# A change to a kernel

A Trainium2 kernel in Tile for eight cores. Each change is traced through the code before it is run; then its result is given, and at the end why.

## The inputs

From the reference program:

~~~python
kernel_name = 'mk_seq_preln_d1_jaxref_r4_ef20d3'
~~~

The reference program's inputs, by name, type and shape, before any split over the cores:

~~~text
L0_attn_x: bfloat16 [8, 1024, 256]
L0_attn_in_proj_w: bfloat16 [1024, 256]
L0_attn_conv_w: bfloat16 [512, 1, 4]
L0_attn_x_proj_w: bfloat16 [96, 512]
L0_attn_dt_proj_w: bfloat16 [512, 64]
L0_attn_dt_proj_b: bfloat16 [512]
L0_attn_A_log: bfloat16 [512, 16]
L0_attn_D: bfloat16 [512]
L0_attn_out_proj_w: bfloat16 [256, 512]
L0_ffn_Ws1: bfloat16 [256, 128]
L0_ffn_Ws2: bfloat16 [128, 256]
L0_ffn_W1: bfloat16 [8, 256, 128]
L0_ffn_W2: bfloat16 [8, 128, 256]
L0_ffn_Wr: bfloat16 [256, 8]
~~~

## The kernel

This version passes the check below.

~~~python
import concourse.bass as bass
from concourse import mybir
from concourse.libnrt import PhysicalAddress, get_dma_mask_from_physical, logical_to_physical_core_id
from concourse.masks import make_identity
BF = mybir.dt.bfloat16
F32 = mybir.dt.float32
AF = mybir.ActivationFunctionType
OP = mybir.AluOpType
CHUNKS = [256, 512, 256]
L, DM, ED, NS, R, K, NE, FF = 1024, 256, 512, 16, 64, 4, 8, 128
NI = ED // 128
GROUPS = [list(range(8))]
def input_shard_spec():
    return {"L0_attn_x": (("core_a", "core_b", "hbm"), None, None)}
def kernel(tc, ins, outs):
    nc = tc.nc
    out = outs[0]
    PS = bass.MemoryType.PSUM
    with (
        tc.tile_pool(name="const", bufs=1) as cp,
        tc.tile_pool(name="pre", bufs=2) as pp,
        tc.tile_pool(name="scan", bufs=4) as sp,
        tc.tile_pool(name="post", bufs=2) as qp,
        tc.tile_pool(name="dram", bufs=2, space=bass.MemoryType.DRAM) as dp,
        tc.tile_pool(name="psb", bufs=2, space=PS) as psb,
        tc.tile_pool(name="psy", bufs=1, space=PS) as psy,
        tc.tile_pool(name="psw", bufs=3, space=PS) as psw,
    ):
        x = ins["L0_attn_x"]
        xs = cp.tile([128, 8, DM], BF, name="xs")
        def load_x(c):
            nc.sync.dma_start(
                out=xs[:, 2 * c : 2 * c + 2, :],
                in_=x[0, 256 * c : 256 * c + 256, :].rearrange("(j p) d -> p j d", p=128),
            )
        win = cp.tile([128, 2, NI, DM], BF, name="win")
        wsrc = ins["L0_attn_in_proj_w"].rearrange("(h p i) d -> p h i d", h=2, p=128)
        convw = cp.tile([128, NI, K], BF, name="convw")
        xw = cp.tile([96, ED], BF, name="xw")
        dtw = cp.tile([128, NI, R], BF, name="dtw")
        alog = cp.tile([128, NI, NS], BF, name="alog")
        dtb_b = cp.tile([128, NI], BF, name="dtb_b")
        dsk = cp.tile([128, NI], BF, name="dsk")
        wo = cp.tile([128, 2, ED], BF, name="wo")
        w1 = cp.tile([128, 2, NE + 1, FF], BF, name="w1")
        w2 = cp.tile([128, NE + 1, DM], BF, name="w2")
        wr = cp.tile([128, 2, NE], BF, name="wr")
        ident = cp.tile([128, 128], BF, name="ident")
        mhalf = cp.tile([128, 1], F32, name="mhalf")
        sel = cp.tile([NE, NE, 128], BF, name="sel")
        wk = cp.tile([128, 2, K, NI, 128], BF, name="wk")
        wz = cp.tile([128, 2, NI, 128], BF, name="wz")
        xwT = cp.tile([128, NI, 96], BF, name="xwT")
        dtwT = cp.tile([R, NI, 128], BF, name="dtwT")
        aneg = cp.tile([128, NI, NS], F32, name="aneg")
        dtb = cp.tile([128, NI], F32, name="dtb")
        diagD = cp.tile([128, NI, 128], BF, name="diagD")
        xnT = cp.tile([128, 2, 3 + L], BF, name="xnT")
        hlast = cp.tile([128, NI, NS], BF, name="hlast")
        woT = cp.tile([128, NI, DM], BF, name="woT")
        def ln_stats(src, NT, pool, tag):
            st = pool.tile([128, NT, nc.vector.BN_STATS_DIM], F32, name="st" + tag)
            mv = pool.tile([128, NT, 2], F32, name="mv" + tag)
            for j in range(NT):
                nc.vector.bn_stats(st[:, j, :], src[:, j, :])
                nc.vector.bn_aggr(mv[:, j, :], st[:, j, :])
            rs = pool.tile([128, NT], F32, name="rs" + tag)
            nc.vector.tensor_scalar_add(rs[:], mv[:, :, 1], 1.0e-5)
            nc.gpsimd.tensor_tensor(out=rs[:], in0=rs[:], in1=mhalf[:].to_broadcast([128, NT]), op=OP.pow)
            return mv, rs
        def ln_apply(src, NT, dst, mv, rs):
            for j in range(NT):
                nc.vector.tensor_scalar(
                    out=dst[:, j, :], in0=src[:, j, :], scalar1=mv[:, j, 0:1], scalar2=rs[:, j : j + 1],
                    op0=OP.subtract, op1=OP.mult,
                )
        def norm_transpose(xn, NT):
            ps = psw.tile([128, 2, NT * 128], BF, name="w")
            for a in range(2):
                for j in range(NT):
                    nc.tensor.transpose(ps[:, a, j * 128 : j * 128 + 128], xn[:, j, a * 128 : a * 128 + 128], ident[:])
            return ps
        def diag_vector(dst, src, n):
            nc.vector.tensor_tensor(
                out=dst, in0=ident[:].unsqueeze(1).to_broadcast([128, n, 128]),
                in1=src.unsqueeze(2).to_broadcast([128, n, 128]), op=OP.mult,
            )
        def diag_pool(dst, src, n):
            nc.gpsimd.affine_select(
                dst, src.unsqueeze(2).to_broadcast([128, n, 128]),
                pattern=[[0, n], [1, 128]], compare_op=OP.is_equal, fill=0.0, base=0, channel_multiplier=-1,
            )
        def silu2(dst, ps):
            th = pp.tile([128, ps.shape[1]], F32, name="th")
            nc.scalar.activation(th[:], ps[:], AF.Tanh, scale=0.5)
            nc.vector.scalar_tensor_tensor(out=dst, in0=th[:], scalar=1.0, in1=ps[:], op0=OP.add, op1=OP.mult)
        def conv(s, i):
            t0, T = s["t0"], s["T"]
            ps = psw.tile([128, T], F32, name="w")
            for q in range(2 * K):
                a, k = q // K, q % K
                nc.tensor.matmul(
                    ps[:], lhsT=wk[:, a, k, i, :], rhs=xnT[:, a, t0 + k : t0 + k + T],
                    start=(q == 0), stop=(q == 2 * K - 1),
                )
            return ps
        def zproj(s, i):
            t0, T = s["t0"], s["T"]
            ps = psw.tile([128, T], F32, name="w")
            for a in range(2):
                nc.tensor.matmul(ps[:], lhsT=wz[:, a, i, :], rhs=xnT[:, a, 3 + t0 : 3 + t0 + T], start=(a == 0), stop=(a == 1))
            return ps
        def xproj(s):
            T, NT, xc = s["T"], s["NT"], s["xc"]
            pd = psw.tile([96, T], F32, name="w")
            for i in range(NI):
                nc.tensor.matmul(pd[:], lhsT=xwT[:, i, :], rhs=xc[:, i, :], start=(i == 0), stop=(i == NI - 1))
            pb = psw.tile([128, NT, NS], F32, name="w")
            for j in range(NT):
                for i in range(NI):
                    nc.tensor.matmul(
                        pb[:, j, :], lhsT=xc[:, i, j * 128 : j * 128 + 128], rhs=xwT[:, i, R : R + NS],
                        start=(i == 0), stop=(i == NI - 1),
                    )
            return pd, pb
        def c_rows(s, dbc):
            T = s["T"]
            cdr = dp.tile([NS, T], BF, name="cdr")
            nc.sync.dma_start(out=cdr[:], in_=dbc[80:96, :])
            cbc = s["cbc"] = pp.tile([128, NS, T], BF, name="cbc", tag=f"cbc{T}", bufs=1)
            nc.sync.dma_start(out=cbc[:], in_=cdr[:].flatten().partition_broadcast(128))
        def soft(s, i, dbc):
            pt = psw.tile([128, s["T"]], F32, name="w")
            nc.tensor.matmul(pt[:], lhsT=dtwT[:, i, :], rhs=dbc[0:R, :], start=True, stop=True)
            nc.scalar.activation(s["delta"][:, i, :], pt[:], AF.Softplus, bias=dtb[:, i : i + 1])
        def dx_transpose(s, j, dx):
            px = psw.tile([128, NI, 128], BF, name="w")
            for i in range(NI):
                nc.tensor.transpose(px[:, i, :], dx[:, i, j * 128 : j * 128 + 128], ident[:])
            return px
        def tiles(s):
            T, NT = s["T"], s["T"] // 128
            s["NT"], s["j0"] = NT, s["t0"] // 128
            s["xc"] = pp.tile([128, NI, T], BF, name="xc", tag=f"xc{T}", bufs=1)
            s["delta"] = pp.tile([128, NI, T], F32, name="delta", tag=f"delta{T}", bufs=1)
            s["diagb"] = pp.tile([128, NT, NS, 128], BF, name="diagb", tag=f"diagb{T}", bufs=1)
            s["dxT"] = pp.tile([128, NT, NI, 128], BF, name="dxT", tag=f"dxT{T}", bufs=1)
            s["a0"] = None
        def startup(s, nxt):
            T, NT = s["T"], s["T"] // 128
            load_x(0)
            nc.scalar.dma_start(out=win[:, 0], in_=wsrc[:, 0])
            nc.sync.dma_start(out=convw[:], in_=ins["L0_attn_conv_w"].rearrange("(p i) o k -> p i (o k)", p=128))
            nc.vector.memset(mhalf[:], -0.5)
            warm = pp.tile([128, 1], F32, name="warm")
            nc.scalar.activation(warm[:], mhalf[:], AF.Exp)
            make_identity(nc, ident[:])
            pw = psw.tile([128, 128], F32, name="w")
            for _ in range(24):
                nc.tensor.matmul(pw[:], lhsT=ident[:], rhs=ident[:], start=True, stop=True)
            nc.scalar.dma_start(out=win[:, 1], in_=wsrc[:, 1])
            nc.sync.dma_start(out=xw[:], in_=ins["L0_attn_x_proj_w"][:, :])
            nc.sync.dma_start(out=dtw[:], in_=ins["L0_attn_dt_proj_w"].rearrange("(p i) r -> p i r", p=128))
            load_x(1)
            load_x(2)
            nc.vector.memset(xnT[:, :, 0:3], 0.0)
            dg = [pp.tile([128, K, 128], BF, name="dg", bufs=4) for i in range(NI)]
            st0 = ln_stats(xs[:, 0:NT, :], NT, pp, "")
            diag_pool(dg[0][:], convw[:, 0, :], K)
            diag_vector(dg[1][:], convw[:, 1, :], K)
            diag_pool(dg[2][:], convw[:, 2, :], K)
            diag_vector(dg[3][:], convw[:, 3, :], K)
            nc.gpsimd.dma_start(out=alog[:], in_=ins["L0_attn_A_log"].rearrange("(p i) n -> p i n", p=128))
            nc.gpsimd.dma_start(out=dtb_b[:], in_=ins["L0_attn_dt_proj_b"].rearrange("(p i) -> p i", p=128))
            nc.gpsimd.dma_start(out=dsk[:], in_=ins["L0_attn_D"].rearrange("(p i) -> p i", p=128))
            xn = pp.tile([128, NT, DM], BF, name="xn")
            ln_apply(xs[:, 0:NT, :], NT, xn, *st0)
            def tap_weights(i):
                ps = psb.tile([128, 2, K, 128], F32, name="b")
                for a in range(2):
                    nc.tensor.matmul(ps[:, a], lhsT=win[:, 0, i, a * 128 : a * 128 + 128], rhs=dg[i][:], start=True, stop=True)
                (nc.scalar.copy if i == 0 else nc.vector.tensor_copy)(wk[:, 0, :, i, :], ps[:, 0])
                nc.scalar.copy(wk[:, 1, :, i, :], ps[:, 1])
            tap_weights(0)
            tap_weights(1)
            ps = norm_transpose(xn, NT)
            nc.vector.tensor_copy(xnT[:, :, 3 : 3 + T], ps[:])
            tap_weights(2)
            pc = [conv(s, 0)]
            tap_weights(3)
            pc.append(conv(s, 1))
            ps = psw.tile([128, NI, 96], BF, name="w")
            for i in range(NI):
                nc.tensor.transpose(ps[:, i, :], xw[:, i::NI], ident[0:96, 0:96])
            silu2(s["xc"][:, 0, :], pc[0])
            nc.vector.tensor_scalar_mul(xwT[:], ps[:], 0.5)
            silu2(s["xc"][:, 1, :], pc[1])
            pc.append(conv(s, 2))
            ps = psw.tile([R, NI, 128], BF, name="w")
            for i in range(NI):
                nc.tensor.transpose(ps[:, i, :], dtw[:, i, :], ident[:])
            nc.vector.tensor_copy(dtwT[:], ps[:])
            stA = ln_stats(xs[:, 2:4, :], 2, pp, "")
            silu2(s["xc"][:, 2, :], pc[2])
            pc.append(conv(s, 3))
            nc.vector.tensor_copy(dtb[:], dtb_b[:])
            xnA = pp.tile([128, 2, DM], BF, name="xn")
            ln_apply(xs[:, 2:4, :], 2, xnA, *stA)
            silu2(s["xc"][:, 3, :], pc[3])
            ps = psb.tile([128, 2, NI, 128], F32, name="b")
            for a in range(2):
                for i in range(NI):
                    nc.tensor.matmul(ps[:, a, i, :], lhsT=win[:, 1, i, a * 128 : a * 128 + 128], rhs=ident[:], start=True, stop=True)
            pd, pb = xproj(s)
            nc.scalar.activation(aneg[:], alog[:], AF.Exp)
            nc.scalar.copy(wz[:, 0], ps[:, 0])
            dbc = pp.tile([96, T], BF, name="dbc")
            nc.vector.tensor_copy(dbc[:], pd[:])
            bt = pp.tile([128, NT, NS], BF, name="bt")
            nc.vector.tensor_copy(bt[:], pb[:])
            c_rows(s, dbc)
            for i in range(NI):
                soft(s, i, dbc)
            nc.vector.tensor_scalar_mul(aneg[:], aneg[:], -1.0)
            diagb, dxT, delta = s["diagb"], s["dxT"], s["delta"]
            diag_vector(diagb[:, 1, 0:4, :], bt[:, 1, 0:4], 4)
            for n in (0, 4):
                diag_pool(diagb[:, 0, n : n + 4, :], bt[:, 0, n : n + 4], 4)
            dx = pp.tile([128, NI, T], BF, name="dx", bufs=1)
            for i in range(NI):
                nc.vector.tensor_tensor(out=dx[:, i, :], in0=delta[:, i, :], in1=s["xc"][:, i, :], op=OP.mult)
            nc.vector.memset(delta[:, :, 0:1], 1.0e30)
            for j in range(NT):
                px = dx_transpose(s, j, dx)
                nc.vector.tensor_copy(dxT[:, j], px[:])
            s["ready"] = True
            diag_vector(diagb[:, 1, 4:8, :], bt[:, 1, 4:8], 4)
            diag_pool(diagb[:, 0, 8:16, :], bt[:, 0, 8:16], 8)
            diag_pool(diagb[:, 1, 8:16, :], bt[:, 1, 8:16], 8)
            nxt["norms"] = [(xnA, 2)]
            unit_decay(units[0])
            unit_input(units[0])
            nc.scalar.copy(wz[:, 1], ps[:, 1])
            unit_decay(units[1])
        def rest_loads():
            load_x(3)
            nc.sync.dma_start(out=wo[:], in_=ins["L0_attn_out_proj_w"].rearrange("(a p) e -> p a e", p=128))
            w1src = ins["L0_ffn_W1"].rearrange("e (a p) f -> p a e f", p=128)
            for a in range(2):
                nc.sync.dma_start(out=w1[:, a, 0:NE, :], in_=w1src[:, a])
            nc.sync.dma_start(out=w1[:, :, NE, :], in_=ins["L0_ffn_Ws1"].rearrange("(a p) f -> p a f", p=128))
            nc.sync.dma_start(out=w2[:, 0:NE, :], in_=ins["L0_ffn_W2"].rearrange("e f d -> f e d"))
            nc.sync.dma_start(out=w2[:, NE, :], in_=ins["L0_ffn_Ws2"][:, :])
            nc.sync.dma_start(out=wr[:], in_=ins["L0_ffn_Wr"].rearrange("(a p) e -> p a e", p=128))
        def later_weights():
            ps = psw.tile([128, NI, DM], BF, name="w")
            for i in range(NI):
                for a in range(2):
                    nc.tensor.transpose(ps[:, i, a * 128 : a * 128 + 128], wo[:, a, i::NI], ident[:])
            yield
            nc.scalar.activation(woT[:], ps[:], AF.Copy, scale=0.25)
            nc.gpsimd.tensor_copy(sel[:], ident[0:NE, 0:NE].unsqueeze(2).to_broadcast([NE, NE, 128]))
            yield
        def norm1(t0):
            j0 = t0 // 128
            xn = pp.tile([128, 2, DM], BF, name="xn")
            st = ln_stats(xs[:, j0 : j0 + 2, :], 2, pp, "")
            yield
            ln_apply(xs[:, j0 : j0 + 2, :], 2, xn, *st)
            yield
            yield from norm1_end(xn, t0)
        def norm1_end(xn, t0):
            ps = norm_transpose(xn, 2)
            nc.vector.tensor_copy(xnT[:, :, 3 + t0 : 3 + t0 + 256], ps[:])
            yield
        def pre(s):
            T = s["T"]
            tiles(s)
            NT, xc, delta, dxT, diagb = s["NT"], s["xc"], s["delta"], s["dxT"], s["diagb"]
            ps = None
            for i in range(NI):
                if ps is not None:
                    silu2(xc[:, i - 1, :], ps)
                ps = conv(s, i)
                yield
            silu2(xc[:, NI - 1, :], ps)
            yield
            pd, pb = xproj(s)
            yield
            dbc = pp.tile([96, T], BF, name="dbc")
            nc.scalar.copy(dbc[:], pd[:])
            bt = pp.tile([128, NT, NS], BF, name="bt")
            nc.scalar.copy(bt[:], pb[:])
            c_rows(s, dbc)
            yield
            dx = pp.tile([128, NI, T], BF, name="dx", bufs=1)
            for i in range(NI):
                soft(s, i, dbc)
                nc.gpsimd.tensor_tensor(out=dx[:, i, :], in0=delta[:, i, :], in1=xc[:, i, :], op=OP.mult)
            yield
            dfirst = pp.tile([128, NI], F32, name="dfirst")
            nc.gpsimd.tensor_copy(dfirst[:], delta[:, :, 0])
            nc.gpsimd.memset(delta[:, :, 0:1], 1.0e30)
            HN = NS // 2
            for nh in range(2):
                for j in range(NT):
                    n = slice(nh * HN, nh * HN + HN)
                    diag_pool(diagb[:, j, n, :], bt[:, j, n], HN)
            a0 = pp.tile([128, NI, NS], F32, name="a0")
            for i in range(NI):
                nc.scalar.activation(a0[:, i, :], aneg[:, i, :], AF.Exp, scale=dfirst[:, i : i + 1])
            yield
            for j in range(0, NT, 2):
                px = [dx_transpose(s, j + q, dx) for q in range(2)]
                yield
                for q in range(2):
                    nc.scalar.copy(dxT[:, j + q], px[q][:])
            s["a0"] = a0
            s["ready"] = True
            yield
        def gate(s):
            T = s["T"]
            zs = s["zs"] = pp.tile([128, NI, T], BF, name="zs", tag=f"zs{T}", bufs=1)
            ps = None
            for i in range(NI + 1):
                if ps is not None:
                    silu2(zs[:, i - 1, :], ps)
                if i < NI:
                    ps = zproj(s, i)
                yield
        def unit_decay(u):
            s, i, g = u["s"], u["i"], u["g"]
            T, NG = s["T"], 1024 // s["T"]
            a = u["a"] = sp.tile([128, NG, T], F32, name="a")
            for n in range(NG):
                nc.scalar.activation(a[:, n, :], s["delta"][:, i, :], AF.Exp, scale=aneg[:, i, g * NG + n : g * NG + n + 1])
        def unit_input(u):
            s, i, g = u["s"], u["i"], u["g"]
            T, NT, NG = s["T"], s["NT"], 1024 // s["T"]
            carries = s["a0"] is not None
            if carries and g == 0:
                cy = s["cy"] = sp.tile([128, NS], BF, name="cy")
                nc.gpsimd.tensor_tensor(out=cy[:], in0=s["a0"][:, i, :], in1=hlast[:, i, :], op=OP.mult)
            b = u["b"] = psb.tile([128, NG, T], F32, name="b")
            NB = 512 // T
            for bk in range(NG // NB):
                ns = slice(bk * NB, bk * NB + NB)
                nn = slice(g * NG + bk * NB, g * NG + bk * NB + NB)
                for j in range(NT):
                    nc.tensor.matmul(
                        b[:, ns, j * 128 : j * 128 + 128], lhsT=s["dxT"][:, j, i, :], rhs=s["diagb"][:, j, nn, :],
                        start=(j == 0), stop=(j == NT - 1) and not carries, skip_group_check=True,
                    )
                if carries:
                    nc.tensor.matmul(b[:, ns, 0], lhsT=ident[:], rhs=s["cy"][:, nn], start=False, stop=True, skip_group_check=True)
        def unit_scan(u):
            s, i, g = u["s"], u["i"], u["g"]
            T, NG = s["T"], 1024 // s["T"]
            n0 = g * NG
            h = sp.tile([128, NG, T], BF, name="h", bufs=3)
            nc.vector.tensor_tensor_scan(
                out=h[:].rearrange("p n t -> p (n t)"), data0=u["a"][:].rearrange("p n t -> p (n t)"),
                data1=u["b"][:].rearrange("p n t -> p (n t)"), initial=0.0, op0=OP.mult, op1=OP.add,
            )
            hc = u["hc"] = sp.tile([128, NG, T], BF, name="hc")
            eng = nc.vector if u["k"] + 1 == len(units) else nc.gpsimd
            eng.tensor_tensor(out=hc[:], in0=h[:], in1=s["cbc"][:, n0 : n0 + NG, :], op=OP.mult)
            if s["c"] + 1 < nch:
                nc.gpsimd.tensor_copy(hlast[:, i, n0 : n0 + NG], h[:, :, T - 1])
        def unit_sum(u):
            s, i, g = u["s"], u["i"], u["g"]
            T, NG = s["T"], 1024 // s["T"]
            n0 = g * NG
            if g == 0:
                s["y"] = psy.tile([128, T], F32, name="y")
                nc.tensor.matmul(s["y"][:], lhsT=diagD[:, i, :], rhs=s["xc"][:, i, :], start=True, stop=False)
            y = s["y"]
            for n in range(NG):
                nc.tensor.matmul(y[:], lhsT=ident[:], rhs=u["hc"][:, n, :], start=False, stop=(n0 + n == NS - 1))
            if n0 + NG == NS:
                if i == 0:
                    s["yg"] = pp.tile([128, NI, T], BF, name="yg", tag=f"yg{T}", bufs=1)
                nc.vector.tensor_tensor(out=s["yg"][:, i, :], in0=y[:], in1=s["zs"][:, i, :], op=OP.mult)
        def mix(s, j):
            ps = psw.tile([128, DM], F32, name="w")
            nc.tensor.matmul(ps[:], lhsT=ident[:], rhs=xs[:, s["j0"] + j, :], start=True, stop=False)
            for i in range(NI):
                nc.tensor.matmul(ps[:], lhsT=s["yg"][:, i, j * 128 : j * 128 + 128], rhs=woT[:, i, :], start=False, stop=(i == NI - 1))
            return ps
        def logits(s, xT):
            NT = s["NT"]
            ps = psw.tile([128, NT, NE], F32, name="w")
            for j in range(NT):
                for a in range(2):
                    nc.tensor.matmul(ps[:, j, :], lhsT=xT[:, a, j * 128 : j * 128 + 128], rhs=wr[:, a, :], start=(a == 0), stop=(a == 1))
            return ps
        def gap(s, ps):
            NT = s["NT"]
            lg = qp.tile([128, NT, NE], F32, name="lg")
            nc.vector.tensor_copy(lg[:], ps[:])
            mx = qp.tile([128, NT, 8], F32, name="mx")
            for j in range(NT):
                nc.vector.max(mx[:, j, :], lg[:, j, :])
            pr = qp.tile([128, NT], F32, name="pr")
            nc.vector.tensor_tensor(out=pr[:], in0=mx[:, :, 1], in1=mx[:, :, 0], op=OP.subtract)
            return lg, mx, pr
        def bias(s, lg, mx, pr):
            NT = s["NT"]
            nc.scalar.activation(pr[:], pr[:], AF.Exp)
            mk = qp.tile([128, NT, NE], F32, name="mk")
            nc.vector.tensor_tensor(out=mk[:], in0=lg[:], in1=mx[:, :, 0:1].to_broadcast([128, NT, NE]), op=OP.is_ge)
            nc.vector.tensor_scalar(out=pr[:], in0=pr[:], scalar1=1.0, scalar2=1.0, op0=OP.add, op1=OP.is_le)
            nc.vector.tensor_tensor(out=mk[:], in0=mk[:], in1=pr[:].unsqueeze(2).to_broadcast([128, NT, NE]), op=OP.mult)
            mb = qp.tile([128, NT, NE], BF, name="mb")
            nc.vector.tensor_scalar(out=mb[:], in0=mk[:], scalar1=1.0, scalar2=1.0e30, op0=OP.subtract, op1=OP.mult)
            return mb
        def bias_transpose(s, mb):
            ps = psw.tile([NE, s["T"]], BF, name="w")
            for j in range(s["NT"]):
                nc.tensor.transpose(ps[:, j * 128 : j * 128 + 128], mb[:, j, :], ident[:])
            return ps
        def up(ps, m, xT):
            for a in range(2):
                nc.tensor.matmul(ps, lhsT=w1[:, a, m, :], rhs=xT[:, a, :], start=(a == 0), stop=(a == 1 and m == NE), skip_group_check=True)
        def masked(ps, m, mT):
            if m < NE:
                nc.tensor.matmul(ps, lhsT=sel[:, m, :], rhs=mT[:], start=False, stop=True, skip_group_check=True)
        def down(j, hT, ps):
            for m in ORDER:
                nc.tensor.matmul(ps[:], lhsT=hT[:, m, j * 128 : j * 128 + 128], rhs=w2[:, m, :], start=(m == ORDER[0]), stop=(m == ORDER[-1]))
        def post(s):
            T, NT = s["T"], s["NT"]
            x1 = qp.tile([128, NT, DM], F32, name="x1", bufs=1)
            ps = None
            for j in range(NT + 1):
                if ps is not None:
                    nc.scalar.copy(x1[:, j - 1, :], ps[:])
                if j < NT:
                    ps = mix(s, j)
                yield
            stt = ln_stats(x1, NT, qp, "2")
            yield
            xn = qp.tile([128, NT, DM], BF, name="xn2", bufs=1)
            ln_apply(x1, NT, xn, *stt)
            yield
            yield
            xT = qp.tile([128, 2, T], BF, name="xT", bufs=1)
            ps = norm_transpose(xn, NT)
            yield
            nc.scalar.copy(xT[:], ps[:])
            yield
            ps = logits(s, xT)
            g = gap(s, ps)
            yield
            yield
            mb = bias(s, *g)
            yield
            ps = bias_transpose(s, mb)
            yield
            mT = qp.tile([NE, T], BF, name="mT")
            nc.scalar.copy(mT[:], ps[:])
            yield
            hT = qp.tile([128, NE + 1, T], BF, name="hT", bufs=1)
            ps = None
            for q in range(len(ORDER) + 1):
                if ps is not None:
                    m = ORDER[q - 1]
                    r = qp.tile([128, T], BF, name="r")
                    nc.scalar.activation(r[:], ps[:], AF.Relu)
                    if m % 2:
                        nc.gpsimd.tensor_tensor(out=hT[:, m, :], in0=r[:], in1=r[:], op=OP.mult)
                    else:
                        nc.vector.tensor_tensor(out=hT[:, m, :], in0=r[:], in1=r[:], op=OP.mult)
                if q < len(ORDER):
                    ps = psw.tile([128, T], F32, name="w")
                    up(ps[:], ORDER[q], xT)
                    masked(ps[:], ORDER[q], mT)
                yield
            fin = qp.tile([128, NT, DM], BF, name="fin", bufs=1)
            for j in range(NT):
                ps = psw.tile([128, DM], F32, name="w")
                down(j, hT, ps)
                nc.vector.tensor_tensor(out=fin[:, j, :], in0=ps[:], in1=x1[:, j, :], op=OP.add)
                yield
            send(s, fin)
            yield
        def last_post(s):
            T, NT = s["T"], s["NT"]
            x1 = qp.tile([128, NT, DM], F32, name="x1", bufs=1)
            ps = [mix(s, j) for j in range(NT)]
            for j in range(NT):
                nc.scalar.copy(x1[:, j, :], ps[j][:])
            stt = ln_stats(x1, NT, qp, "2")
            xn = qp.tile([128, NT, DM], BF, name="xn2", bufs=1)
            ln_apply(x1, NT, xn, *stt)
            xT = qp.tile([128, 2, T], BF, name="xT", bufs=1)
            ps = norm_transpose(xn, NT)
            nc.scalar.copy(xT[:, 0], ps[:, 0])
            nc.vector.tensor_copy(xT[:, 1], ps[:, 1])
            g = gap(s, logits(s, xT))
            pre_act = {NE: psy.tile([128, T], F32, name="y")[:]}
            big = [psb.tile([128, 4, T], F32, name="b") for _ in range(2)]
            for m in range(NE):
                pre_act[m] = big[m // 4][:, m % 4, :]
            for m in ORDER:
                if m == NE:
                    up(pre_act[m], m, xT)
            for q in range(0, NE, 2):
                for a in range(2):
                    for m in (q, q + 1):
                        nc.tensor.matmul(
                            pre_act[m], lhsT=w1[:, a, m, :], rhs=xT[:, a, :], start=(a == 0 and m == q), stop=False, skip_group_check=True
                        )
            mb = bias(s, *g)
            ps = bias_transpose(s, mb)
            mT = qp.tile([NE, T], BF, name="mT")
            nc.vector.tensor_copy(mT[:], ps[:])
            hT = qp.tile([128, NE + 1, T], BF, name="hT", bufs=1)
            for m in ORDER:
                masked(pre_act[m], m, mT)
                r = qp.tile([128, T], F32, name="rl", bufs=4)
                nc.scalar.activation(r[:], pre_act[m], AF.Relu)
                nc.vector.scalar_tensor_tensor(out=hT[:, m, :], in0=pre_act[m], scalar=0.0, in1=r[:], op0=OP.max, op1=OP.mult)
            fin = qp.tile([128, NT, DM], BF, name="fin", bufs=1)
            for j in range(NT):
                ps = psw.tile([128, DM], F32, name="w")
                down(j, hT, ps)
                nc.vector.tensor_tensor(out=fin[:, j, :], in0=ps[:], in1=x1[:, j, :], op=OP.add)
            send(s, fin)
        def send(s, fin):
            c, t0, T, NT = s["c"], s["t0"], s["T"], s["NT"]
            for arm in tc.SwitchCoreId([mybir.EngineType.Pool]):
                rank = arm.logical % 8
                root = arm.logical - rank
                phys = [logical_to_physical_core_id(root + q, arm.node_id_4) for q in range(8)]
                assert phys[rank] == arm.pa.phys
                if rank != 0:
                    pa = PhysicalAddress.from_phys(phys[0], node_id=arm.node_id_4)
                    cc.remote_dma(
                        every[c][rank], fin[:].rearrange("p j d -> p (j d)"), remote_sem=cc.sems[c], pid=pa.pnc, routing_id=pa.rid,
                        dma_engine_mask=get_dma_mask_from_physical(phys[rank], phys[0]),
                    )
            nc.sync.dma_start(out=out[0, t0 : t0 + T, :].rearrange("(j p) d -> p j d", p=128), in_=fin[:])
        def receive(s):
            c, t0, T, NT = s["c"], s["t0"], s["T"], s["NT"]
            ev = every[c]
            for arm in tc.SwitchCoreId([mybir.EngineType.Pool]):
                rank = arm.logical % 8
                root = arm.logical - rank
                phys = [logical_to_physical_core_id(root + q, arm.node_id_4) for q in range(8)]
                if rank == 0:
                    inc = sum(get_dma_mask_from_physical(p, phys[0]).bit_count() for p in phys[1:])
                    if c == 0:
                        cc.wait_entry_barrier(synchronizes=[e[:] for e in every])
                    cc.wait_inc(cc.sems[c], inc, acquire=[ev[:]])
                    for j in range(NT):
                        nc.gpsimd.dma_start(
                            out=out[1:8, t0 + j * 128 : t0 + j * 128 + 128, :], in_=ev[1:8, :, j * DM : j * DM + DM]
                        )
            yield
        ORDER = [NE] + list(range(NE))
        nch = len(CHUNKS)
        t0s = [sum(CHUNKS[:c]) for c in range(nch)]
        every = [dp.tile([8, 128, CHUNKS[c] // 128 * DM], BF, name=f"every{c}", bufs=1) for c in range(nch)]
        st = [dict(c=c, t0=t0s[c], T=CHUNKS[c]) for c in range(nch)]
        units = [
            dict(s=st[c], i=i, g=g) for c in range(nch) for i in range(NI) for g in range(NS * CHUNKS[c] // 1024)
        ]
        for k, u in enumerate(units):
            u["k"] = k
        def chain(*gens):
            for g in gens:
                yield from g
        def sub(c):
            if c == 1:
                yield from norm1_end(st[1]["norms"][0][0], t0s[1])
                yield from norm1(t0s[1] + 256)
            else:
                yield from norm1(t0s[c])
        def dprep():
            diag_pool(diagD[:], dsk[:], NI)
            yield
        def idle(n):
            for _ in range(n):
                yield
        work = [
            [(chain(dprep(), gate(st[0])), 2), (chain(sub(1), pre(st[1]), gate(st[1])), 1)],
            [(chain(gate(st[1]), sub(2), pre(st[2]), gate(st[2])), 1), (chain(later_weights(), idle(2), post(st[0]), idle(4), receive(st[0])), 1)],
            [(chain(idle(2), post(st[1])), 2)],
        ]
        work[0][1] = (chain(sub(1), pre(st[1])), 1)
        E = mybir.EngineType
        with tc.collective(replica_groups=GROUPS, shared_outs=[e[:] for e in every], sems=nch) as cc:
            with tc.manual_schedule(engines={E.Activation, E.PE, E.DVE, E.Pool}):
                tiles(st[0])
                startup(st[0], st[1])
            rest_loads()
            with tc.manual_schedule(engines={E.Activation, E.PE}):
                for k, u in enumerate(units):
                    c = u["s"]["c"]
                    for v, fn in ((k + 2, unit_decay), (k + 1, unit_input)):
                        if v < len(units):
                            assert "ready" in units[v]["s"], (k, v)
                            fn(units[v])
                    unit_scan(u)
                    if k >= 2:
                        unit_sum(units[k - 2])
                    for g, r in work[c]:
                        for _ in range(r + (r == 1 and k < 3)):
                            next(g, None)
                    if k + 1 == len(units) or units[k + 1]["s"]["c"] != c:
                        for g, _ in work[c]:
                            print("left", c, sum(1 for _ in g))
                unit_sum(units[-2])
                unit_sum(units[-1])
                last_post(st[2])
                for _ in chain(receive(st[1]), receive(st[2])):
                    pass
~~~

## The check

Each version is built for the chip and then run in the instruction-level simulator with its race detector on. The run must end, and the outputs must be finite and agree with the reference within bounds. A version can fail by a data race, a semaphore race, a deadlock, NaN or inf, wrong values, a read of memory that it has not written, or a refusal by the build. The simulator fills memory that was never written with NaN and refuses most reads of bytes that still belong to an earlier tile. Tile gives a tile its slot at its first write; tiles of one tag take their slots in the order in which the code first writes them, while other ready work may be reordered; a deadlock over slots is found when the kernel is built.

## Change 1, to the kernel above

~~~diff
--- before.py
+++ after.py
@@ -146,6 +146,10 @@
             s["diagb"] = pp.tile([128, NT, NS, 128], BF, name="diagb", tag=f"diagb{T}", bufs=1)
             s["dxT"] = pp.tile([128, NT, NI, 128], BF, name="dxT", tag=f"dxT{T}", bufs=1)
             s["a0"] = None
+        def spin(n):
+            t = psy.tile([128, 128], F32, name="y")
+            for _ in range(n):
+                nc.tensor.matmul(t[:], lhsT=ident[:], rhs=ident[:], start=True, stop=True)
         def startup(s, nxt):
             T, NT = s["T"], s["T"] // 128
             load_x(0)
@@ -155,9 +159,7 @@
             warm = pp.tile([128, 1], F32, name="warm")
             nc.scalar.activation(warm[:], mhalf[:], AF.Exp)
             make_identity(nc, ident[:])
-            pw = psw.tile([128, 128], F32, name="w")
-            for _ in range(24):
-                nc.tensor.matmul(pw[:], lhsT=ident[:], rhs=ident[:], start=True, stop=True)
+            spin(30)
             nc.scalar.dma_start(out=win[:, 1], in_=wsrc[:, 1])
             nc.sync.dma_start(out=xw[:], in_=ins["L0_attn_x_proj_w"][:, :])
             nc.sync.dma_start(out=dtw[:], in_=ins["L0_attn_dt_proj_w"].rearrange("(p i) r -> p i r", p=128))
@@ -166,54 +168,60 @@
             nc.vector.memset(xnT[:, :, 0:3], 0.0)
             dg = [pp.tile([128, K, 128], BF, name="dg", bufs=4) for i in range(NI)]
             st0 = ln_stats(xs[:, 0:NT, :], NT, pp, "")
-            diag_pool(dg[0][:], convw[:, 0, :], K)
+            diag_vector(dg[0][:], convw[:, 0, :], K)
             diag_vector(dg[1][:], convw[:, 1, :], K)
             diag_pool(dg[2][:], convw[:, 2, :], K)
-            diag_vector(dg[3][:], convw[:, 3, :], K)
+            diag_pool(dg[3][:], convw[:, 3, :], K)
             nc.gpsimd.dma_start(out=alog[:], in_=ins["L0_attn_A_log"].rearrange("(p i) n -> p i n", p=128))
             nc.gpsimd.dma_start(out=dtb_b[:], in_=ins["L0_attn_dt_proj_b"].rearrange("(p i) -> p i", p=128))
             nc.gpsimd.dma_start(out=dsk[:], in_=ins["L0_attn_D"].rearrange("(p i) -> p i", p=128))
             xn = pp.tile([128, NT, DM], BF, name="xn")
             ln_apply(xs[:, 0:NT, :], NT, xn, *st0)
-            def tap_weights(i):
-                ps = psb.tile([128, 2, K, 128], F32, name="b")
+            def taps(i, ps):
                 for a in range(2):
-                    nc.tensor.matmul(ps[:, a], lhsT=win[:, 0, i, a * 128 : a * 128 + 128], rhs=dg[i][:], start=True, stop=True)
-                (nc.scalar.copy if i == 0 else nc.vector.tensor_copy)(wk[:, 0, :, i, :], ps[:, 0])
-                nc.scalar.copy(wk[:, 1, :, i, :], ps[:, 1])
-            tap_weights(0)
-            tap_weights(1)
-            ps = norm_transpose(xn, NT)
-            nc.vector.tensor_copy(xnT[:, :, 3 : 3 + T], ps[:])
-            tap_weights(2)
+                    nc.tensor.matmul(ps[a], lhsT=win[:, 0, i, a * 128 : a * 128 + 128], rhs=dg[i][:], start=True, stop=True)
+            def taps_out(i, ps):
+                (nc.scalar.copy if i == 0 else nc.vector.tensor_copy)(wk[:, 0, :, i, :], ps[0])
+                nc.scalar.copy(wk[:, 1, :, i, :], ps[1])
+            def big():
+                t = psb.tile([128, 2, K, 128], F32, name="b")
+                return [t[:, 0], t[:, 1]]
+            pt = [big(), big()]
+            taps(0, pt[0])
+            taps(1, pt[1])
+            taps_out(0, pt[0])
+            px = norm_transpose(xn, NT)
+            pt.append([psw.tile([128, K, 128], F32, name="w")[:] for _ in range(2)])
+            taps(2, pt[2])
+            taps_out(1, pt[1])
+            nc.vector.tensor_copy(xnT[:, :, 3 : 3 + T], px[:])
+            pt.append(big())
+            taps(3, pt[3])
+            taps_out(2, pt[2])
+            taps_out(3, pt[3])
             pc = [conv(s, 0)]
-            tap_weights(3)
+            px = psw.tile([128, NI, 96], BF, name="w")
+            for i in range(NI):
+                nc.tensor.transpose(px[:, i, :], xw[:, i::NI], ident[0:96, 0:96])
+            nc.vector.tensor_scalar_mul(xwT[:], px[:], 0.5)
             pc.append(conv(s, 1))
-            ps = psw.tile([128, NI, 96], BF, name="w")
-            for i in range(NI):
-                nc.tensor.transpose(ps[:, i, :], xw[:, i::NI], ident[0:96, 0:96])
             silu2(s["xc"][:, 0, :], pc[0])
-            nc.vector.tensor_scalar_mul(xwT[:], ps[:], 0.5)
+            px = psw.tile([R, NI, 128], BF, name="w")
+            for i in range(NI):
+                nc.tensor.transpose(px[:, i, :], dtw[:, i, :], ident[:])
+            nc.vector.tensor_copy(dtwT[:], px[:])
+            pc.append(conv(s, 2))
             silu2(s["xc"][:, 1, :], pc[1])
-            pc.append(conv(s, 2))
-            ps = psw.tile([R, NI, 128], BF, name="w")
-            for i in range(NI):
-                nc.tensor.transpose(ps[:, i, :], dtw[:, i, :], ident[:])
-            nc.vector.tensor_copy(dtwT[:], ps[:])
-            stA = ln_stats(xs[:, 2:4, :], 2, pp, "")
+            pc.append(conv(s, 3))
             silu2(s["xc"][:, 2, :], pc[2])
-            pc.append(conv(s, 3))
+            silu2(s["xc"][:, 3, :], pc[3])
             nc.vector.tensor_copy(dtb[:], dtb_b[:])
-            xnA = pp.tile([128, 2, DM], BF, name="xn")
-            ln_apply(xs[:, 2:4, :], 2, xnA, *stA)
-            silu2(s["xc"][:, 3, :], pc[3])
-            ps = psb.tile([128, 2, NI, 128], F32, name="b")
+            pz = psb.tile([128, 2, NI, 128], F32, name="b")
             for a in range(2):
                 for i in range(NI):
-                    nc.tensor.matmul(ps[:, a, i, :], lhsT=win[:, 1, i, a * 128 : a * 128 + 128], rhs=ident[:], start=True, stop=True)
+                    nc.tensor.matmul(pz[:, a, i, :], lhsT=win[:, 1, i, a * 128 : a * 128 + 128], rhs=ident[:], start=True, stop=True)
             pd, pb = xproj(s)
             nc.scalar.activation(aneg[:], alog[:], AF.Exp)
-            nc.scalar.copy(wz[:, 0], ps[:, 0])
             dbc = pp.tile([96, T], BF, name="dbc")
             nc.vector.tensor_copy(dbc[:], pd[:])
             bt = pp.tile([128, NT, NS], BF, name="bt")
@@ -221,6 +229,7 @@
             c_rows(s, dbc)
             for i in range(NI):
                 soft(s, i, dbc)
+            spin(20)
             nc.vector.tensor_scalar_mul(aneg[:], aneg[:], -1.0)
             diagb, dxT, delta = s["diagb"], s["dxT"], s["delta"]
             diag_vector(diagb[:, 1, 0:4, :], bt[:, 1, 0:4], 4)
@@ -237,11 +246,13 @@
             diag_vector(diagb[:, 1, 4:8, :], bt[:, 1, 4:8], 4)
             diag_pool(diagb[:, 0, 8:16, :], bt[:, 0, 8:16], 8)
             diag_pool(diagb[:, 1, 8:16, :], bt[:, 1, 8:16], 8)
-            nxt["norms"] = [(xnA, 2)]
             unit_decay(units[0])
             unit_input(units[0])
-            nc.scalar.copy(wz[:, 1], ps[:, 1])
+            for a in range(2):
+                nc.scalar.copy(wz[:, a], pz[:, a])
             unit_decay(units[1])
+            spin(16)
+            nxt["stats"] = ln_stats(xs[:, 2:4, :], 2, pp, "")
         def rest_loads():
             load_x(3)
             nc.sync.dma_start(out=wo[:], in_=ins["L0_attn_out_proj_w"].rearrange("(a p) e -> p a e", p=128))
@@ -261,18 +272,17 @@
             nc.scalar.activation(woT[:], ps[:], AF.Copy, scale=0.25)
             nc.gpsimd.tensor_copy(sel[:], ident[0:NE, 0:NE].unsqueeze(2).to_broadcast([NE, NE, 128]))
             yield
-        def norm1(t0):
+        def norm1(t0, st=None):
             j0 = t0 // 128
             xn = pp.tile([128, 2, DM], BF, name="xn")
-            st = ln_stats(xs[:, j0 : j0 + 2, :], 2, pp, "")
-            yield
+            if st is None:
+                st = ln_stats(xs[:, j0 : j0 + 2, :], 2, pp, "")
+                yield
             ln_apply(xs[:, j0 : j0 + 2, :], 2, xn, *st)
             yield
-            yield from norm1_end(xn, t0)
-        def norm1_end(xn, t0):
             ps = norm_transpose(xn, 2)
-            nc.vector.tensor_copy(xnT[:, :, 3 + t0 : 3 + t0 + 256], ps[:])
-            yield
+            yield
+            nc.scalar.copy(xnT[:, :, 3 + t0 : 3 + t0 + 256], ps[:])
         def pre(s):
             T = s["T"]
             tiles(s)
@@ -292,20 +302,30 @@
             bt = pp.tile([128, NT, NS], BF, name="bt")
             nc.scalar.copy(bt[:], pb[:])
             c_rows(s, dbc)
+            HN = NS // 2
+            for j in range(NT):
+                if j % 4 == 1:
+                    btf = pp.tile([128, NS], F32, name="btf")
+                    nc.vector.tensor_copy(btf[:], pb[:, j, :])
+                    for n in range(NS):
+                        nc.vector.tensor_scalar_mul(diagb[:, j, n, :], ident[:], btf[:, n : n + 1])
+                elif j % 4 == 3:
+                    btf = pp.tile([128, NS], F32, name="btf")
+                    nc.vector.tensor_copy(btf[:], pb[:, j, :])
+                    s["diag_act"] = (j, btf)
+                else:
+                    for nh in range(2):
+                        n = slice(nh * HN, nh * HN + HN)
+                        diag_pool(diagb[:, j, n, :], bt[:, j, n], HN)
             yield
             dx = pp.tile([128, NI, T], BF, name="dx", bufs=1)
             for i in range(NI):
                 soft(s, i, dbc)
                 nc.gpsimd.tensor_tensor(out=dx[:, i, :], in0=delta[:, i, :], in1=xc[:, i, :], op=OP.mult)
-            yield
             dfirst = pp.tile([128, NI], F32, name="dfirst")
-            nc.gpsimd.tensor_copy(dfirst[:], delta[:, :, 0])
+            nc.scalar.copy(dfirst[:], delta[:, :, 0])
+            yield
             nc.gpsimd.memset(delta[:, :, 0:1], 1.0e30)
-            HN = NS // 2
-            for nh in range(2):
-                for j in range(NT):
-                    n = slice(nh * HN, nh * HN + HN)
-                    diag_pool(diagb[:, j, n, :], bt[:, j, n], HN)
             a0 = pp.tile([128, NI, NS], F32, name="a0")
             for i in range(NI):
                 nc.scalar.activation(a0[:, i, :], aneg[:, i, :], AF.Exp, scale=dfirst[:, i : i + 1])
@@ -315,6 +335,10 @@
                 yield
                 for q in range(2):
                     nc.scalar.copy(dxT[:, j + q], px[q][:])
+                if j + 3 == NT - 1:
+                    q, btf = s["diag_act"]
+                    for n in range(NS):
+                        nc.scalar.activation(diagb[:, q, n, :], ident[:], AF.Copy, scale=btf[:, n : n + 1])
             s["a0"] = a0
             s["ready"] = True
             yield
@@ -362,7 +386,7 @@
                 out=h[:].rearrange("p n t -> p (n t)"), data0=u["a"][:].rearrange("p n t -> p (n t)"),
                 data1=u["b"][:].rearrange("p n t -> p (n t)"), initial=0.0, op0=OP.mult, op1=OP.add,
             )
-            hc = u["hc"] = sp.tile([128, NG, T], BF, name="hc")
+            hc = u["hc"] = sp.tile([128, NG, T], BF, name="hc", bufs=5)
             eng = nc.vector if u["k"] + 1 == len(units) else nc.gpsimd
             eng.tensor_tensor(out=hc[:], in0=h[:], in1=s["cbc"][:, n0 : n0 + NG, :], op=OP.mult)
             if s["c"] + 1 < nch:
@@ -467,10 +491,10 @@
                     m = ORDER[q - 1]
                     r = qp.tile([128, T], BF, name="r")
                     nc.scalar.activation(r[:], ps[:], AF.Relu)
-                    if m % 2:
-                        nc.gpsimd.tensor_tensor(out=hT[:, m, :], in0=r[:], in1=r[:], op=OP.mult)
+                    if T == 512 and m % 2:
+                        nc.vector.tensor_tensor(out=hT[:, m, :], in0=r[:], in1=r[:], op=OP.mult)
                     else:
-                        nc.vector.tensor_tensor(out=hT[:, m, :], in0=r[:], in1=r[:], op=OP.mult)
+                        nc.scalar.activation(hT[:, m, :], r[:], AF.Square)
                 if q < len(ORDER):
                     ps = psw.tile([128, T], F32, name="w")
                     up(ps[:], ORDER[q], xT)
@@ -502,30 +526,36 @@
             big = [psb.tile([128, 4, T], F32, name="b") for _ in range(2)]
             for m in range(NE):
                 pre_act[m] = big[m // 4][:, m % 4, :]
-            for m in ORDER:
-                if m == NE:
-                    up(pre_act[m], m, xT)
-            for q in range(0, NE, 2):
-                for a in range(2):
-                    for m in (q, q + 1):
-                        nc.tensor.matmul(
-                            pre_act[m], lhsT=w1[:, a, m, :], rhs=xT[:, a, :], start=(a == 0 and m == q), stop=False, skip_group_check=True
-                        )
+            up(pre_act[NE], NE, xT)
+            def ups(lo, hi):
+                for q in range(lo, hi, 2):
+                    for a in range(2):
+                        for m in (q, q + 1):
+                            nc.tensor.matmul(
+                                pre_act[m], lhsT=w1[:, a, m, :], rhs=xT[:, a, :], start=(a == 0 and m == q), stop=False, skip_group_check=True
+                            )
+            ups(0, 4)
             mb = bias(s, *g)
             ps = bias_transpose(s, mb)
+            ups(4, NE)
             mT = qp.tile([NE, T], BF, name="mT")
             nc.vector.tensor_copy(mT[:], ps[:])
             hT = qp.tile([128, NE + 1, T], BF, name="hT", bufs=1)
             for m in ORDER:
                 masked(pre_act[m], m, mT)
+            for m in ORDER:
                 r = qp.tile([128, T], F32, name="rl", bufs=4)
                 nc.scalar.activation(r[:], pre_act[m], AF.Relu)
                 nc.vector.scalar_tensor_tensor(out=hT[:, m, :], in0=pre_act[m], scalar=0.0, in1=r[:], op0=OP.max, op1=OP.mult)
             fin = qp.tile([128, NT, DM], BF, name="fin", bufs=1)
-            for j in range(NT):
-                ps = psw.tile([128, DM], F32, name="w")
-                down(j, hT, ps)
-                nc.vector.tensor_tensor(out=fin[:, j, :], in0=ps[:], in1=x1[:, j, :], op=OP.add)
+            pf = [psw.tile([128, DM], F32, name="w") for j in range(NT)]
+            for m in ORDER:
+                for j in range(NT):
+                    nc.tensor.matmul(pf[j][:], lhsT=hT[:, m, j * 128 : j * 128 + 128], rhs=w2[:, m, :], start=(m == ORDER[0]), stop=(m == ORDER[-1]))
+            for j in range(NT):
+                nc.vector.tensor_tensor(out=fin[:, j, :], in0=pf[j][:], in1=x1[:, j, :], op=OP.add)
+            for _ in receive(st[1]):
+                pass
             send(s, fin)
         def send(s, fin):
             c, t0, T, NT = s["c"], s["t0"], s["T"], s["NT"]
@@ -537,14 +567,14 @@
                 if rank != 0:
                     pa = PhysicalAddress.from_phys(phys[0], node_id=arm.node_id_4)
                     cc.remote_dma(
-                        every[c][rank], fin[:].rearrange("p j d -> p (j d)"), remote_sem=cc.sems[c], pid=pa.pnc, routing_id=pa.rid,
+                        every[c][rank].rearrange("(j p) d -> p j d", p=128), fin[:], remote_sem=cc.sems[c], pid=pa.pnc, routing_id=pa.rid,
                         dma_engine_mask=get_dma_mask_from_physical(phys[rank], phys[0]),
                     )
             nc.sync.dma_start(out=out[0, t0 : t0 + T, :].rearrange("(j p) d -> p j d", p=128), in_=fin[:])
         def receive(s):
             c, t0, T, NT = s["c"], s["t0"], s["T"], s["NT"]
             ev = every[c]
-            for arm in tc.SwitchCoreId([mybir.EngineType.Pool]):
+            for arm in tc.SwitchCoreId([mybir.EngineType.Pool, mybir.EngineType.SP]):
                 rank = arm.logical % 8
                 root = arm.logical - rank
                 phys = [logical_to_physical_core_id(root + q, arm.node_id_4) for q in range(8)]
@@ -553,15 +583,13 @@
                     if c == 0:
                         cc.wait_entry_barrier(synchronizes=[e[:] for e in every])
                     cc.wait_inc(cc.sems[c], inc, acquire=[ev[:]])
-                    for j in range(NT):
-                        nc.gpsimd.dma_start(
-                            out=out[1:8, t0 + j * 128 : t0 + j * 128 + 128, :], in_=ev[1:8, :, j * DM : j * DM + DM]
-                        )
-            yield
+                    nc.sync.dma_start(out=out[1:8, t0 : t0 + T, :], in_=ev[1:8])
+            yield
+        LAG = 3
         ORDER = [NE] + list(range(NE))
         nch = len(CHUNKS)
         t0s = [sum(CHUNKS[:c]) for c in range(nch)]
-        every = [dp.tile([8, 128, CHUNKS[c] // 128 * DM], BF, name=f"every{c}", bufs=1) for c in range(nch)]
+        every = [dp.tile([8, CHUNKS[c], DM], BF, name=f"every{c}", bufs=1) for c in range(nch)]
         st = [dict(c=c, t0=t0s[c], T=CHUNKS[c]) for c in range(nch)]
         units = [
             dict(s=st[c], i=i, g=g) for c in range(nch) for i in range(NI) for g in range(NS * CHUNKS[c] // 1024)
@@ -573,8 +601,11 @@
                 yield from g
         def sub(c):
             if c == 1:
-                yield from norm1_end(st[1]["norms"][0][0], t0s[1])
-                yield from norm1(t0s[1] + 256)
+                g = norm1(t0s[1] + 256)
+                h = norm1(t0s[1], st[1]["stats"])
+                done = object()
+                while (next(h, done), next(g, done)) != (done, done):
+                    yield
             else:
                 yield from norm1(t0s[c])
         def dprep():
@@ -586,7 +617,7 @@
         work = [
             [(chain(dprep(), gate(st[0])), 2), (chain(sub(1), pre(st[1]), gate(st[1])), 1)],
             [(chain(gate(st[1]), sub(2), pre(st[2]), gate(st[2])), 1), (chain(later_weights(), idle(2), post(st[0]), idle(4), receive(st[0])), 1)],
-            [(chain(idle(2), post(st[1])), 2)],
+            [(chain(idle(5), post(st[1])), 2)],
         ]
         work[0][1] = (chain(sub(1), pre(st[1])), 1)
         E = mybir.EngineType
@@ -595,7 +626,7 @@
                 tiles(st[0])
                 startup(st[0], st[1])
             rest_loads()
-            with tc.manual_schedule(engines={E.Activation, E.PE}):
+            with tc.manual_schedule(engines={E.Activation, E.PE, E.Pool}):
                 for k, u in enumerate(units):
                     c = u["s"]["c"]
                     for v, fn in ((k + 2, unit_decay), (k + 1, unit_input)):
@@ -603,16 +634,16 @@
                             assert "ready" in units[v]["s"], (k, v)
                             fn(units[v])
                     unit_scan(u)
-                    if k >= 2:
-                        unit_sum(units[k - 2])
+                    if k >= LAG:
+                        unit_sum(units[k - LAG])
                     for g, r in work[c]:
                         for _ in range(r + (r == 1 and k < 3)):
                             next(g, None)
                     if k + 1 == len(units) or units[k + 1]["s"]["c"] != c:
                         for g, _ in work[c]:
                             print("left", c, sum(1 for _ in g))
-                unit_sum(units[-2])
-                unit_sum(units[-1])
+                for u in units[-LAG:]:
+                    unit_sum(u)
                 last_post(st[2])
-                for _ in chain(receive(st[1]), receive(st[2])):
+                for _ in receive(st[2]):
                     pass
~~~

### Trace

1. Hunks in order.
- `spin(n)`: new tiles of tag "y" in `psy` (one bank); replaces `pw`, called with 30, 20 and 16.
- Startup: `dg[0]` moves to DVE and `dg[3]` to Pool; `tap_weights` splits into `taps`/`taps_out`, tap 2 taking two `psw` tiles; convs and transposes are reordered; `pz` is copied to `wz` later; `xnA` is replaced by `nxt["stats"]`.
- `norm1`: optional statistics, and a transpose held across a yield; the copy moves to ACT.
- `pre`: `diagb` is filled by Pool, DVE (`btf`) and ACT (`diag_act`); `dfirst` moves to ACT.
- `hc` gets 5 buffers; `post` squares on ACT or DVE.
- `last_post`: `ups` is split, all `masked` calls come first, `pf` is interleaved, and `receive(st[1])` comes before `send`.
- `every` becomes `[8, T, DM]`; `receive` uses one SP DMA and a Pool+SP switch.
- `LAG = 3`; `sub(1)` interleaves two generators; `idle(5)`; Pool joins the main manual schedule.

2. PSUM banks. `psb` has 2 slots of 4 KiB (4 banks), `psy` 1 bank, `psw` 3 banks: 8 in all, unchanged. A spin tile is `[128,128]` F32, 512 B, within the slot for y. Do the spins block `psy`? All accesses to them are PE writes, and the next writer of the tag is also PE, later in order. The first `unit_sum` comes after `spin(16)`. This closes.

3. Startup slots, `psb`. `pt[0]` and `pt[1]` take both slots. `pt[3]` needs one back, and `taps_out(0, pt[0])` is emitted before `taps(3, pt[3])`. `pz` comes after `taps_out(1)` and `taps_out(3)`, so a slot is free. `unit_input(units[0])` takes the other while `pz` lives. At k=0 `unit_input(units[1])` needs a third tile, and `nc.scalar.copy(wz[:, a], pz[:, a])` has been emitted by then. No cycle.

4. Startup slots, `psw`. The norm `px` plus the two tiles of `pt[2]` make 3. `pc[0]` follows the copy to `xnT`, which frees one; the xw transpose and `pc[1]` follow `taps_out(2)`. Before the dtw transpose, both `tensor_scalar_mul(xwT...)` and `silu2` of `pc[0]` are emitted, so `px` and `pc[2]` fit beside `pc[1]`. `pc[3]` follows `silu2` of `pc[1]` and the `dtwT` copy. `pd` and `pb` follow all four silus. Each slot's last reader precedes its next writer in program order, so the fixed engine orders cannot wait on each other here.

5. Names and contents. `wk[:, :, :, i, :]` is filled by `taps_out(i)` for i=0..3 before `conv(s, 0)`. `xwT` and `dtwT` are written before `xproj` and `soft`. `nxt["stats"]` is set at startup's end; `sub(1)` reads `st[1]["stats"]` only at its first `next`, later. `norm1_end` and `norms` have no remaining user.

6. Does `sub(1)` finish both halves? Trip 1: h applies, g takes statistics. Trip 2: h transposes, g applies. Trip 3: h copies and ends, g transposes; `(done, None) != (done, done)`, so it yields. Trip 4: g copies and ends, the loop stops, and `pre` starts in the same trip with `conv(s,0)`. Columns 259..514 and 515..770 of `xnT` are written before the conv. Statistics tags hold two slots: startup's set is dead when g needs its own, after h's set took the second. `xn` likewise. This closes.

7. The `ready` assertion. There are 16, 32 and 16 units. Chunk 1 is first needed at k=14 (v=16). Nexts by k=13: 3·2+11 = 17. Needed: 3 for `sub`, then 4 convs, silu, xproj, diag, dx, a0 (trip 12), two transpose trips, and ready on trip 15. Chunk 2 is needed at k=46; nexts from k=16 to 45 are 30; needed 5 (gate) + 3 + 9 + 2 = 19. Both hold.

8. `diagb` coverage. With NT=4, j=0 and 2 go to Pool, j=1 to DVE, and j=3 to ACT when `j + 3 == NT - 1`, that is at loop j=0, before `s["ready"] = True`. With NT=2, j=0 goes to Pool and j=1 to DVE, and the ACT arm is not entered. `ident * btf` per partition gives the same diagonal, rounded to bf16 once, as `bt` was. `btf` has two slots: chunk 1 uses both, and chunk 2 writes its only one after the first was consumed. ACT's per-partition scale pointer is legal: the Trainium skill's ScalarE page takes scale and bias as immediates or pointer operands. DVE's `pb` read and ACT's are in one bank, which could collide if unordered, but both go through the same tile, and same-bank accesses by two engines are serialized.

9. Slot reuse across chunks 0 and 2 (tag `diagb256`, one buffer). Chunk 0's last `unit_input` is emitted at k=14; chunk 2's first `diag_pool` falls near k=30. `cbc256` and `xc256` are last read by k=15, before that. `delta[:, :, 0:1]` is set by Pool after ACT copied `dfirst` and Pool read it for `dx`, emitted in that order.

10. `psw` in the main loop. Across yields the pre/gate generator holds at most 2 (`pd`,`pb` or two `px`), and the other at most 1 (mix, up, a held transpose, `later_weights`). Each trip consumes before it allocates. In chunk 0, `gate(st[0])` holds 1 while `sub(1)` holds 1. The maximum is 3, so it fits.

11. `LAG = 3`. At k, `hc(k)` is written before `unit_sum(k-3)`: 4 live of 5. Units 13, 14 and 15 are summed at k=16, 17 and 18; `post(st[0])` first mixes at k=20. Units 45..47 are summed at k=48..50; `idle(5)` at two trips per k lets the first mix run at k=50, after that k's `unit_sum(units[47])`. The tail sums 61, 62 and 63. `diagD` is written at k=0 and first used at k=3.

12. SBUF, in bytes per partition with 32 B padding: const about 43,300; pre about 103,680; scan 16,384+128+6,144+10,240 = 32,896; post about 28,928. The sum is near 208,800, against about 212,800. The growth is 2,048 for `hc` and 128 for `btf`. It fits with about 4 KiB left.

13. `last_post`. Each bank of `big` holds an even/odd m pair; only the even m's first matmul has start. The odd m finds bits clear and overwrites, as the skill's PSUM page gives for `first_mm` over a bank. `ups(4, NE)` uses the second tile. `masked` adds with start=False before any read. `pf[0]` and `pf[1]` are separate banks, so interleaved starts do not clear each other.

14. Transfers. The sender writes `every[c][rank]` as p, j, d with row 128j+p, matching `out[1:8, t0 : t0 + T, :]` from `ev[1:8]`. Shapes agree: [128,2,256] or [128,4,256], and [7,T,256]. The awaited count still comes from the engine masks. SP's read follows `wait_inc(..., acquire=[ev[:]])`; how the wait reaches SP in the two-engine switch is not printed.

15. Could Pool's fixed order hang between cores? Rank 0 waits for chunk c after its own earlier Pool work; other ranks never wait on rank 0's receive. Chunk 1's send is drained before `receive(st[1])`. No cycle of cores appears. For the squares, ACT reads `r` it wrote itself, a same-engine dependency that Tile tracks.

16. Weighing: no fault emerged. The riskiest new access is SP's read of `ev[1:8]`; the line that orders it is `cc.wait_inc(cc.sems[c], inc, acquire=[ev[:]])`. The residual risk is that unseen wait and the Pool order around the switches. The forecast is a pass.

Verdict before the run: it passes the check (chance of passing: 73 in 100).

### Result

The version passed the check.

## Why change 1 passed

A near version read memory that it had not written, or went out of bounds:

~~~text
concourse.bass_interp.WorkerFailure: Worker process crashed during simulation: 1 (exit code 1), 4 (exit code 1), 6 (exit code 1)
Worker 1 raised RuntimeError: Attempt to read data for sbuf tensor yg_1336 (id: 186) accessed memory that's uninitialized
(The other workers' errors are in this exception's `raised`, and on stderr.)
~~~

From that version to this one:

~~~diff
--- before.py
+++ after.py
@@ -618,5 +618,5 @@
             [(chain(dprep(), gate(st[0])), 2), (chain(sub(1), pre(st[1]), gate(st[1])), 1)],
             [(chain(gate(st[1]), sub(2), pre(st[2]), gate(st[2])), 1), (chain(later_weights(), idle(2), post(st[0]), idle(4), receive(st[0])), 1)],
-            [(chain(idle(2), post(st[1])), 2)],
+            [(chain(idle(5), post(st[1])), 2)],
         ]
         work[0][1] = (chain(sub(1), pre(st[1])), 1)
~~~

The place most easily broken is the first read of `yg` by `post(st[1])`. Raising the lag from 2 to `LAG = 3` moves `unit_sum(units[47])`, the last writer of chunk 1's `yg`, from k=49 to k=50.

`idle(n)` takes n calls of `next`, and `work[2]` makes two calls per k from k=48. With `idle(2)` the third call, at k=49, runs `mix(s, 0)`. Its loop over `NI` reads `s["yg"][:, i, ...]` for i=0 to 3, but only `unit_sum(units[46])` has been emitted by then. The i=3 part is written after the read in the code. Dependencies are drawn from accesses already traced, and PE keeps code order under `manual_schedule`, so nothing makes `mix` wait for that write.

That matches the message: an uninitialized read of `yg_1336`. The name does not give the chunk, but by the counts only chunk 1's `yg512` tile is read before its last write, and its tag has no earlier tile. With `idle(5)` the sixth call, the second at k=50, runs `mix(s, 0)`, after that k's `unit_sum(units[47])`.

The kernel before the change used `idle(2)` safely because its lag of 2 summed unit 47 at k=49, before the generators ran. The deciding rule, that a tile's write must precede its read in the emitted code, comes from the code's order and the message.

On a chip. No chip run of this version is shown, and a pass in the simulator leaves that open.

The trace in hindsight. The forecast was right. Step 11 decided it: it counted "the first mix run at k=50, after that k's `unit_sum(units[47])`", exactly what the near version lacks.

Step 15 is false in "Rank 0 waits for chunk c after its own earlier Pool work": by default `cc.wait_inc` executes nothing and holds no engine; later accesses to `ev`, here the `nc.sync.dma_start`, wait for the count.

Step 14 left open how the wait reaches SP; that settled rule answers it, since `acquire=[ev[:]]` covers the read on whatever engine issues it. The pass agrees, and also settles the doubt over Pool's order around the switches for the simulator.

The recounted trips in step 7 and the byte sum in step 12 hold.

To carry over. When a change lengthens the lag between producing units and summing them in a hand-interleaved loop, recount for each generator the trip of its first read against the trip of the last delayed write, including the calls per trip.
